# A change to a kernel

A Trainium2 kernel in raw Bass. Each change is traced through the code before it is run; then its result is given, and at the end why.

## The inputs

From the reference program:

~~~python
kernel_name = 'mk_cond_resid_d2_seqx_r4_5b225a'
~~~

The reference program's inputs, by name, type and shape:

~~~text
x: float32 [2, 1024, 256]
cond_1024: float32 [2, 256]
L0_cond_base_layer: float32 [256, 256]
L0_cond_w1: float32 [256, 256]
L0_cond_b1: float32 [256]
L0_cond_w2: float32 [256, 4096]
L0_cond_b2: float32 [4096]
L0_cond_ln_g: float32 [256]
L0_cond_ln_b: float32 [256]
L1_cond_Wx: float32 [256, 256]
L1_cond_Wh: float32 [256, 256]
L1_cond_b: float32 [256]
~~~

## The kernel

This version passes the check below.

~~~python
from contextlib import ExitStack
import numpy as np
import concourse.bass as bass
from concourse import mybir
F32, F16 = mybir.dt.float32, mybir.dt.float16
ACT, ALU = mybir.ActivationFunctionType, mybir.AluOpType
P = 128
NB = 2
T = 1024
D = 256
NM = D // P
RANK = 8
COLS = NM * NB
BLOCK = 32
HALF = BLOCK // 2
NBLOCK = T // BLOCK
SCALE = 256.0
LN_EPS = 1e-5
A, B = 0, 1
def cond_recurrence(nc, x, cond, base, w1, b1, w2, b2, ln_g, ln_b, wx, wh, b, out):
    ctx = ExitStack()
    with ctx:
        def sb(name, shape, dt=F32):
            return ctx.enter_context(nc.sbuf_tensor(name, shape, dt))
        def pb(name, shape, dt=F32):
            return ctx.enter_context(nc.psum_tensor(name, shape, dt))
        def sem(name):
            return ctx.enter_context(nc.semaphore(name))
        ident = sb("ident", [P, P])
        ident16 = sb("ident16", [P, P], F16)
        wh_f = sb("wh_f", [P, NM, D])
        wx_f = sb("wx_f", [P, NM, D])
        base_f = sb("base_f", [P, NM, D])
        w1_f = sb("w1_f", [P, NM, D])
        w2_f = sb("w2_f", [P, NM, 2 * D * RANK])
        wh_s = sb("wh_s", [P, 2, NM, D], F16)
        wx_s = sb("wx_s", [P, 2, NM, D], F16)
        base_s = sb("base_s", [P, 2, NM, D], F16)
        lay_s = sb("lay_s", [P, 2, NB, NM, D], F16)
        b_row = sb("b_row", [1, D])
        b_rest = sb("b_rest", [1, D])
        b_parts = sb("b_parts", [1, 3, D], F16)
        b_w = sb("b_w", [P, D], F16)
        ones = sb("ones", [P, HALF * NB], F16)
        cond_r = sb("cond_r", [NB, D])
        cond_n = sb("cond_n", [NB, D])
        cond_c = sb("cond_c", [P, COLS])
        stats = sb("stats", [NB, 6])
        mv = sb("mv", [NB, 2])
        veps = sb("veps", [NB, 1])
        rstd = sb("rstd", [NB, 2])
        warm = sb("warm", [NB, 1])
        vec_r = sb("vec_r", [3 * NM, P])
        vec_c = sb("vec_c", [P, 3, NM])
        ae = sb("ae", [P, NM, NB])
        hid = sb("hid", [P, NM, NB])
        hid_s = sb("hid_s", [P, NM, 2, NB], F16)
        w2_s = sb("w2_s", [P, 2, NM, 2 * D * RANK], F16)
        b2_q = sb("b2_q", [4, P * RANK])
        ab_f = sb("ab_f", [P, 4, NB, RANK])
        ab_st = sb("ab_st", [P, 4, NB, 4, RANK], F16)
        ab_t = sb("ab_t", [NB * 4 * RANK, 4, P], F16)
        xa_s = sb("xa_s", [NB * 4 * RANK, 2, NB, BLOCK], F16)
        x_in = sb("x_in", [P, P])
        x_f = sb("x_f", [P, BLOCK, NM, NB])
        x_s = sb("x_s", [P, 2, NM, NB, BLOCK], F16)
        y_new = sb("y_new", [P, BLOCK, NM, NB])
        y_cur = sb("y_cur", [P, BLOCK, NM, NB])
        y_s = sb("y_s", [P, 2, BLOCK, NM, NB], F16)
        h_f = sb("h_f", [P, BLOCK, COLS])
        h_pre = sb("h_pre", [P, 2, NM, NB], F16)
        h_rnd = sb("h_rnd", [P, 2, NM, NB], F16)
        h_lo = sb("h_lo", [P, 2, NM, NB], F16)
        o_sum = sb("o_sum", [P, HALF * COLS])
        o_row = sb("o_row", [HALF * COLS, P])
        acc = [pb(f"acc{par}", [P, 512]) for par in range(2)]
        pre = [pb(f"pre{half}", [P, NM, 512]) for half in range(2)]
        p_w = pb("p_w", [P, 512])
        p_f = pb("p_f", [P, 512])
        s_cond, s_vec, s_w1, s_b2, s_base = sem("s_cond"), sem("s_vec"), sem("s_w1"), sem("s_b2"), sem("s_base")
        s_w2 = [sem(f"s_w2_{n}") for n in range(7)]
        s_wh, s_wx, s_b, s_bw = sem("s_wh"), sem("s_wx"), sem("s_b"), sem("s_bw")
        s_ident = sem("s_ident")
        s_ones = sem("s_ones")
        s_hi = sem("s_hi")
        s_split = sem("s_split")
        s_bparts = sem("s_bparts")
        s_var = sem("s_var")
        s_sqrt = sem("s_sqrt")
        s_norm = sem("s_norm")
        s_turn0 = sem("s_turn0")
        s_condc = sem("s_condc")
        s_vecc = sem("s_vecc")
        s_ae = sem("s_ae")
        s_hmm = sem("s_hmm")
        s_hid = sem("s_hid")
        s_hidhi = sem("s_hidhi")
        s_w2hi = sem("s_w2hi")
        s_w2lo = sem("s_w2lo")
        s_abcol = sem("s_abcol")
        s_abst = sem("s_abst")
        s_abt = sem("s_abt")
        s_abts = sem("s_abts")
        s_basehi = sem("s_basehi")
        s_baselo = sem("s_baselo")
        s_xa = sem("s_xa")
        s_xahi = sem("s_xahi")
        s_xas = sem("s_xas")
        s_layhi = sem("s_layhi")
        s_layer = sem("s_layer")
        s_link = sem("s_link")
        s_sum = [sem("s_sumA"), sem("s_sumB")]
        s_presum = [sem("s_presumA"), sem("s_presumB")]
        s_hpre = [sem("s_hpreA"), sem("s_hpreB")]
        s_hrnd = [sem("s_hrndA"), sem("s_hrndB")]
        s_hf = [sem("s_hfA"), sem("s_hfB")]
        s_hlo = [sem("s_hloA"), sem("s_hloB")]
        s_hkeep = [sem("s_hkeepA"), sem("s_hkeepB")]
        s_fill = sem("s_fill")
        s_b2turn, s_b2seed = sem("s_b2turn"), sem("s_b2seed")
        s_xhi0, s_yhi0, s_ylo0, s_yrest = sem("s_xhi0"), sem("s_yhi0"), sem("s_ylo0"), sem("s_yrest")
        s_laysum, s_mark, s_basein = sem("s_laysum"), sem("s_mark"), sem("s_basein")
        s_seed = [sem("s_seed0"), sem("s_seed1")]
        s_xload = sem("s_xload")
        s_xfree = sem("s_xfree")
        s_xturn = sem("s_xturn")
        s_xsplit = sem("s_xsplit")
        s_ymm = sem("s_ymm")
        s_ysplit = sem("s_ysplit")
        s_osum = sem("s_osum")
        s_oturn = sem("s_oturn")
        s_orow = sem("s_orow")
        s_store = sem("s_store")
        s_ofree = sem("s_ofree")
        s_own = sem("s_own")
        W2_LOADS = [(0, 0, P), (1, 0, P), (0, P, 3 * P), (1, P, 3 * P), (0, 3 * P, 4 * P),
                    (1, 3 * P, 3 * P + P // 2), (1, 3 * P + P // 2, 4 * P)]
        W2_PIECES = [(0, 0, 0, P), (1, 0, 1, P), (2, 1, 0, P), (2, 2, 0, P), (3, 1, 1, P), (3, 2, 1, P), (4, 3, 0, P),
                     (5, 3, 1, P // 2), (6, 3, 1, P)]
        def piece(n):
            load, q, k, end = W2_PIECES[n]
            d = slice(end - P // 2 if n >= 7 else 0, end)
            return load, q, k, d, slice((q * P + d.start) * RANK, (q * P + d.stop) * RANK)
        x_rows = x.rearrange("b t (m p) -> t m b p", p=P)
        out_rows = out.rearrange("b t (m p) -> t m b p", p=P)
        cols = lambda ap: ap.rearrange("p t m b -> p (t m b)")
        def take(eng, s, n):
            eng.wait_ge(s, n)
            eng.sem_clear(s)
        PARTS = [(0, 0), (1, 0), (0, 1), (1, 1)]
        LAYER = [(bb, mo, ki, pw, px) for bb in range(NB) for mo in range(NM) for ki in range(NM) for pw, px in PARTS]
        PRODUCTS = [(mo, None, 0, 0) for mo in range(NM)] + [(mo, ki, pw, py) for mo in range(NM) for ki in range(NM)
                                                             for pw, py in PARTS]
        INPUT = sorted(PRODUCTS, key=lambda product: product[0])
        TILES = [(mo, ki) for mo in range(NM) for ki in range(NM)]
        FILL, FIRST_FILL, LAYERS, SEED = 2, 6, 8, 10
        def z_cols(half, u):
            at = (half * (HALF // 2) + u // 2) * COLS
            return slice(at, at + COLS)
        block = ctx.enter_context(nc.Block())
        @block.sync
        def _(sync):
            def load_w2(n):
                k, d0, d1 = W2_LOADS[n]
                part = slice(d0 * RANK, d1 * RANK)
                sync.dma_start(w2_f[:, k, part], w2[k * P:(k + 1) * P, part]).then_inc(s_w2[n], 16)
            sync.dma_start(cond_r[:, :], cond).then_inc(s_cond, 16)
            sync.dma_start(vec_r[2 * NM:3 * NM, :], b1.rearrange("(m p) -> m p", p=P)).then_inc(s_vec, 16)
            load_w2(0)
            sync.dma_start(w1_f[:, :, :], w1.rearrange("(k p) n -> p k n", p=P)).then_inc(s_w1, 16)
            sync.dma_start(b2_q[:, :], b2.rearrange("(q n) -> q n", q=4)).then_inc(s_b2, 16)
            for n in range(1, len(W2_LOADS)):
                load_w2(n)
                if n == 2:
                    sync.dma_start(x_in[:, :], x_rows[0:BLOCK]).then_inc(s_xload, 16)
            sync.dma_start(base_f[:, :, :], base.rearrange("(k p) n -> p k n", p=P)).then_inc(s_base, 16)
            sync.dma_start(wh_f[:, :, :], wh.rearrange("(k p) n -> p k n", p=P)).then_inc(s_wh, 16)
            sync.dma_start(wx_f[:, :, :], wx.rearrange("(k p) n -> p k n", p=P)).then_inc(s_wx, 16)
            sync.wait_ge(s_xfree, 1)
            sync.dma_start(x_in[:, :], x_rows[BLOCK:2 * BLOCK]).then_inc(s_xload, 16)
            sync.sem_inc(s_ofree, 1)
            def store(q, t0, more=True):
                sync.wait_ge(s_orow, q + 1)
                sync.dma_start(out_rows[t0], o_row[:, :]).then_inc(s_store, 16)
                sync.wait_ge(s_store, (q + 1) * 16)
                if more:
                    sync.sem_inc(s_ofree, 1)
            with sync.Fori(0, NBLOCK - 2) as i:
                sync.wait_ge(s_xfree, i + 2)
                sync.dma_start(x_in[:, :], x_rows[bass.ds((i + 2) * BLOCK, BLOCK)]).then_inc(s_xload, 16)
                for half in range(2):
                    store(i * 2 + half, bass.ds(i * BLOCK + half * HALF, HALF))
            for q in range(2 * (NBLOCK - 2), 2 * NBLOCK):
                store(q, slice(q * HALF, (q + 1) * HALF), more=q < 2 * NBLOCK - 1)
        @block.gpsimd
        def _(pool):
            nc.gpsimd.memset(ident[:, :], 0.0).then_inc(s_ident, 1)
            nc.gpsimd.memset(ident16[:, :], 0.0).then_inc(s_ident, 1)
            nc.gpsimd.memset(ones[:, :], 1.0).then_inc(s_ones, 1)
            nc.gpsimd.memset(b_w[:, :], 0.0).then_inc(s_ones, 1)
            nc.gpsimd.memset(ab_st[:, :, :, :, :], 0.0).then_inc(s_ones, 1)
            pool.wait_ge(s_ident, 2)
            for e in (ident, ident16):
                nc.gpsimd.affine_select(out=e[:, :], in_=e[:, :], compare_op=ALU.not_equal, fill=1.0,
                                        base=0, pattern=[[-1, P]], channel_multiplier=1).then_inc(s_ident, 1)
            pool.dma_start(b_row[:, :], b.rearrange("(a n) -> a n", a=1)).then_inc(s_b, 16)
            def step(n, ins):
                ins.then_inc(s_bparts, 1)
                pool.wait_ge(s_bparts, n)
            pool.wait_ge(s_b, 16)
            step(1, nc.gpsimd.tensor_scalar(b_row[:, :], b_row[:, :], SCALE, None, ALU.mult))
            step(2, nc.gpsimd.tensor_copy(b_parts[:, 0, :], b_row[:, :]))
            step(3, nc.gpsimd.tensor_sub(b_rest[:, :], b_row[:, :], b_parts[:, 0, :]))
            step(4, nc.gpsimd.tensor_copy(b_parts[:, 1, :], b_rest[:, :]))
            step(5, nc.gpsimd.tensor_sub(b_parts[:, 2, :], b_rest[:, :], b_parts[:, 1, :]))
            pool.wait_ge(s_ones, 2)
            pool.dma_start(b_w[0:3, :], b_parts[0:1, :, :]).then_inc(s_bw, 16)
        @block.tensor
        def _(pe):
            turned = [0]
            def turn_x():
                turned[0] += 1
                pe.wait_ge(s_xload, 16 * turned[0])
                nc.tensor.transpose(p_w[:, 0:P], x_in[:, :], ident[:, :]).then_inc(s_xturn, 1)
            def turn_out(last=False):
                pe.wait_ge(s_osum, 1)
                if not last:
                    pe.sem_clear(s_osum)
                nc.tensor.transpose(p_w[0:HALF * COLS, 0:P], o_sum[:, :], ident[:, :]).then_inc(s_oturn, 1)
            def layer_products(todo):
                py = p_w[:, P:2 * P].rearrange("p (m b t) -> p m b t", m=NM, b=NB)
                for bb, mo, ki, pw, px in todo:
                    last = nc.tensor.matmul(py[:, mo, bb, :], lay_s[:, pw, bb, ki, mo * P:(mo + 1) * P],
                                            x_s[:, px, ki, bb, :], start=(bb, mo, ki, pw, px) == LAYER[0],
                                            stop=True, skip_group_check=True)
                return last
            def input_products(half, todo):
                t = slice(half * HALF, (half + 1) * HALF)
                for mo, ki, pw, py in todo:
                    dst = pre[half][:, mo, 0:HALF * NB]
                    out_channels = slice(mo * P, (mo + 1) * P)
                    if ki is None:
                        last = nc.tensor.matmul(dst, b_w[:, out_channels], ones[:, :], start=True, stop=True,
                                                skip_group_check=True)
                    else:
                        last = nc.tensor.matmul(dst, wx_s[:, pw, ki, out_channels], y_s[:, py, t, ki, :],
                                                start=False, stop=True, skip_group_check=True)
                return last
            def share(todo, n, k):
                return todo[k * n:(k + 1) * n]
            def state_products(todo, h):
                for pw, mo, ki in todo:
                    last = nc.tensor.matmul(pre[A][:, mo, 0:NB], wh_s[:, pw, ki, mo * P:(mo + 1) * P], h[:, 0, ki, :],
                                            start=False, stop=True, skip_group_check=True)
                return last
            def clear_states(half):
                pe.sem_clear(s_hpre[half])
                pe.sem_clear(s_hrnd[half])
            def chain_step(half, u, last=False):
                par = u % 2
                full = acc[par][:, z_cols(half, u)].rearrange("p (m b) -> p m b", b=NB)
                def onto(dst, pw, mo, ki, h):
                    return nc.tensor.matmul(dst, wh_s[:, pw, ki, mo * P:(mo + 1) * P], h[:, par, ki, :],
                                            start=False, stop=True, skip_group_check=True)
                for ki in range(NM):
                    pe.wait_ge(s_hpre[half], NM * u + ki + 1)
                    for mo in range(NM):
                        for pw in range(2):
                            onto(full[:, mo, :], pw, mo, ki, h_pre)
                if not last:
                    pe.wait_ge(s_hrnd[half], u + 1)
                    for mo in range(NM):
                        for ki in range(NM):
                            done = onto(pre[half][:, mo, u * NB:(u + 1) * NB], 0, mo, ki, h_rnd)
                        done.then_inc(s_presum[half], 1)
                pe.wait_ge(s_hlo[half], u + 1)
                for mo, ki in TILES:
                    done = onto(full[:, mo, :], 0, mo, ki, h_lo)
                done.then_inc(s_sum[half], 1)
            def half_steps(half, first=False, last=False):
                for u in range(1 if first else 0, HALF):
                    if SEED <= u < SEED + 2 and not (last and half == B):
                        take(pe, s_seed[u % 2], 1)
                    if first and u < 3:
                        pe.wait_ge(s_seed[u % 2], 1)
                    chain_step(half, u, last=last and half == B and u == HALF - 1)
                    if first and 3 <= u < 5:
                        pe.sem_clear(s_seed[u % 2])
                    if u == 1 and not first:
                        turn_out()
                    fill = u - (FIRST_FILL if first else FILL)
                    if 0 <= fill < 3 and not (last and half == B):
                        if fill == 0 and half == B:
                            take(pe, s_ysplit, 1)
                        if first and fill == 0:
                            pe.wait_ge(s_layer, 2 * NB)
                            pe.wait_ge(s_yrest, 1)
                        filled = input_products(1 - half, share(INPUT, 6, fill))
                        if fill == 2:
                            filled.then_inc(s_fill, 1)
                    if u == 6 and not first:
                        clear_states(1 - half)
                    if u == 7 and not first:
                        pe.sem_clear(s_hlo[1 - half])
                    if half == A and not last:
                        if u == 5:
                            turn_x()
                        if u == LAYERS + 1:
                            take(pe, s_xsplit, 1)
                        if LAYERS < u <= LAYERS + 5:
                            product = layer_products(share(LAYER, 7, u - LAYERS - 1))
                        if u == LAYERS + 5:
                            product.then_inc(s_ymm, 1)
            pe.wait_ge(s_ident, 4)
            pe.wait_ge(s_cond, 16)
            for k in range(NM):
                nc.tensor.transpose(p_w[:, k * NB:(k + 1) * NB], cond_r[:, k * P:(k + 1) * P], ident[0:NB, 0:NB])
            pe.wait_ge(s_vec, 48)
            nc.tensor.transpose(p_w[:, 64:64 + 3 * NM], vec_r[:, :], ident[0:3 * NM, 0:3 * NM]).then_inc(s_turn0, 1)
            pe.wait_ge(s_norm, 1)
            for k in range(NM):
                last = nc.tensor.transpose(acc[0][:, k * NB:(k + 1) * NB], cond_n[:, k * P:(k + 1) * P],
                                           ident[0:NB, 0:NB])
            last.then_inc(s_turn0, 1)
            pe.wait_ge(s_ae, 1)
            pe.wait_ge(s_w1, 16)
            for mo in range(NM):
                for k in range(NM):
                    last = nc.tensor.matmul(p_w[:, 256 + mo * NB:256 + (mo + 1) * NB], w1_f[:, k, mo * P:(mo + 1) * P],
                                            ae[:, k, :], start=k == 0, stop=k == NM - 1)
            last.then_inc(s_hmm, 1)
            pe.wait_ge(s_ones, 3)
            zeros = ab_st[:, :].rearrange("p q b s r -> p (q b s r)")
            for bb in range(NB):
                for k in range(NM):
                    marked = nc.tensor.matmul(pre[B][:, bb, k * D:(k + 1) * D], ident16[:, :], zeros, start=k == 0,
                                              stop=True, skip_group_check=True)
            marked.then_inc(s_mark, 1)
            pe.wait_ge(s_b2, 16)
            for r in range(RANK):
                nc.tensor.transpose(acc[1][:, 64 + 4 * r:64 + 4 * (r + 1)],
                                    b2_q[:, :].rearrange("q (p r) -> q r p", r=RANK)[:, r, :], ident[0:4, 0:4])
            nc.tensor.matmul(acc[0][:, 64:64 + P], ident16[:, :], zeros[:, 0:P],
                             start=True, stop=True, skip_group_check=True).then_inc(s_b2turn, 1)
            pe.wait_ge(s_hid, 1)
            pe.wait_ge(s_b2seed, 1)
            for n in range(len(W2_PIECES)):
                _, q, k, d, part = piece(n)
                if n == 2:
                    turn_x()
                for pw, ready in ((0, s_w2hi), (1, s_w2lo)):
                    pe.wait_ge(ready, n + 1)
                    for r in range(RANK):
                        c = 64 + (q * RANK + r) * 2 * NB
                        w = w2_s[:, pw, k, part].rearrange("p (d r) -> p r d", r=RANK)
                        last = nc.tensor.matmul(acc[0][d, c:c + 2 * NB], w[:, r, :],
                                                hid_s[:, k].rearrange("p s b -> p (s b)"),
                                                start=False, stop=True, skip_group_check=True)
            last.then_inc(s_abcol, 1)
            def turn_ab(side, bank):
                for k in range(NM):
                    q = 2 * side + k
                    done = nc.tensor.matmul(pre[A][0:NB * 4 * RANK, bank, k * P:(k + 1) * P],
                                            ab_st[:, q].rearrange("p b s r -> p (b s r)"), ident16[:, :],
                                            start=k == 0, stop=True, skip_group_check=True)
                done.then_inc(s_abt, 1)
            py = p_w[:, P:2 * P].rearrange("p (m c) -> p m c", m=NM)
            pe.wait_ge(s_xsplit, 1)
            pe.wait_ge(s_baselo, 1)
            for mo in range(NM):
                for ki in range(NM):
                    for pw, px in PARTS:
                        nc.tensor.matmul(py[:, mo, :], base_s[:, pw, ki, mo * P:(mo + 1) * P],
                                         x_s[:, px, ki, :, :].rearrange("p b t -> p (b t)"),
                                         start=mo + ki + pw + px == 0, stop=True, skip_group_check=True)
            pe.wait_ge(s_abst, 1)
            turn_ab(1, 0)
            pe.wait_ge(s_abst, 2)
            for bb in range(NB):
                rows = slice(bb * 4 * RANK, (bb + 1) * 4 * RANK)
                for ki in range(NM):
                    for px in range(2):
                        xa = nc.tensor.matmul(acc[1][rows, bb * BLOCK:(bb + 1) * BLOCK],
                                              ab_st[:, ki, bb].rearrange("p s r -> p (s r)"), x_s[:, px, ki, bb, :],
                                              start=ki + px == 0, stop=True, skip_group_check=True)
            xa.then_inc(s_xa, 1)
            turn_ab(0, 1)
            pe.sem_clear(s_xsplit)
            pe.wait_ge(s_abts, 1)
            pe.wait_ge(s_xas, 1)
            for mo in range(NM):
                for px in range(2):
                    product = nc.tensor.matmul(py[:, mo, :], ab_t[:, 2 + mo, :],
                                               xa_s[:, px, :, :].rearrange("p b t -> p (b t)"),
                                               start=False, stop=True, skip_group_check=True)
            product.then_inc(s_ymm, 1)
            for par in range(2):
                nc.tensor.matmul(acc[par][:, 0:HALF * COLS], ident16[:, :], ident16[:, 0:HALF * COLS], start=True,
                                 stop=True, skip_group_check=True)
            pe.wait_ge(s_abts, 2)
            pe.wait_ge(s_bw, 16)
            input_products(A, [product for product in INPUT if product[1] is None])
            pe.wait_ge(s_hi, 2)
            pe.wait_ge(s_hpre[A], NM)
            state_products([(0, mo, ki) for mo, ki in TILES], h_pre)
            pe.wait_ge(s_hlo[A], 1)
            state_products([(0, mo, ki) for mo, ki in TILES], h_lo)
            pe.wait_ge(s_split, 3)
            state_products([(1, mo, 0) for mo in range(NM)], h_pre)
            pe.wait_ge(s_yhi0, 1)
            input_products(A, [product for product in INPUT if product[1] is not None and product[3] == 0])
            pe.wait_ge(s_ylo0, 1)
            input_products(A, [product for product in INPUT if product[1] is not None and product[3] == 1])
            pe.wait_ge(s_split, 4)
            for mo in range(NM):
                state_products([(1, mo, 1)], h_pre).then_inc(s_presum[A], 1)
            pe.wait_ge(s_basein, 1)
            for bb in range(NB):
                rows = slice(bb * 4 * RANK, (bb + 1) * 4 * RANK)
                for k in range(NM):
                    product = nc.tensor.matmul(pre[B][:, bb, k * D:(k + 1) * D], ab_t[rows, k, :],
                                               ab_t[rows, 2:4, :].rearrange("p k d -> p (k d)"), start=False,
                                               stop=True, skip_group_check=True)
                product.then_inc(s_laysum, 1)
            half_steps(A, first=True)
            for _ in range(NBLOCK - 2):
                half_steps(B)
                half_steps(A)
            half_steps(B)
            half_steps(A, last=True)
            half_steps(B, last=True)
            turn_out(last=True)
        @block.scalar
        def _(act):
            def give_pre(n, m, src, func, scale):
                nc.scalar.activation(h_pre[:, n % 2, m, :], src, func, scale=scale).then_inc(s_hpre[(n // HALF) % 2], 1)
            def give_h(n, src, func, scale, rounded=True, final=False):
                half = (n // HALF) % 2
                if not final:
                    nc.scalar.activation(p_f[:, 0:COLS], src, func, scale=scale).then_inc(s_hf[half], 1)
                if rounded:
                    nc.scalar.activation(h_rnd[:, n % 2].rearrange("p m b -> p (m b)"), src, func,
                                         scale=scale).then_inc(s_hrnd[half], 1)
                nc.scalar.activation(h_f[:, (n - 1) % BLOCK, :], src, func, scale=scale).then_inc(s_hkeep[half], 1)
            def layer_high(bb, k):
                act.wait_ge(s_laysum, bb + 1)
                nc.scalar.copy(lay_s[:, 0, bb, k, :], pre[B][:, bb, k * D:(k + 1) * D]).then_inc(s_layhi, 1)
            def first_step():
                act.wait_ge(s_seed[0], 1)
                for m in range(NM):
                    give_pre(1, m, pre[A][:, m, 0:NB], ACT.Tanh, 1.0 / SCALE)
                src = pre[A][:, :, 0:NB]
                nc.scalar.activation(p_f[:, 0:COLS].rearrange("p (m b) -> p m b", b=NB), src, ACT.Tanh,
                                     scale=1.0 / SCALE).then_inc(s_hf[A], 1)
                nc.scalar.activation(h_f[:, 0, :].rearrange("p (m b) -> p m b", b=NB), src, ACT.Tanh,
                                     scale=1.0 / SCALE).then_inc(s_hkeep[A], 1)
                nc.scalar.activation(h_rnd[:, 1], src, ACT.Tanh, scale=1.0 / SCALE).then_inc(s_hrnd[A], 1)
            def half_block(half, first=False, last=False):
                for u in range(1 if first else 0, HALF):
                    final = last and u == HALF - 1
                    n = half * HALF + u + 1
                    if not final:
                        for m in range(NM):
                            act.wait_ge(s_presum[half], NM * u + m + 1)
                            give_pre(n, m, pre[half][:, m, u * NB:(u + 1) * NB], ACT.Tanh, 1.0 / SCALE)
                    act.wait_ge(s_sum[half], u if first else u + 1)
                    give_h(n, acc[u % 2][:, z_cols(half, u)], ACT.Tanh, 1.0 / SCALE,
                           rounded=not (last and u >= HALF - 2), final=final)
                    if u == 1 and not first:
                        act.sem_clear(s_presum[1 - half])
                        act.sem_clear(s_sum[1 - half])
                    if first and u < NM * NB:
                        layer_high(u // NM, u % NM)
                    if first and u == 6:
                        act.wait_ge(s_yrest, 1)
                        nc.scalar.copy(y_cur[:, :, :, :].rearrange("p t m b -> p (t m b)"),
                                       y_new[:, :, :, :].rearrange("p t m b -> p (t m b)"))
            for n, v in enumerate((ln_g, ln_b)):
                act.dma_start(vec_r[n * NM:(n + 1) * NM, :], v.rearrange("(m p) -> m p", p=P)).then_inc(s_vec, 16)
            act.wait_ge(s_var, 1)
            nc.scalar.activation(rstd[:, 1:2], veps[:, :], ACT.Sqrt).then_inc(s_sqrt, 1)
            nc.scalar.activation(warm[:, :], veps[:, :], ACT.Gelu)
            def w2_high(n):
                load, q, k, d, part = piece(n)
                act.wait_ge(s_w2[load], 16)
                nc.scalar.copy(w2_s[:, 0, k, part], w2_f[:, k, part]).then_inc(s_w2hi, 1)
            w2_high(0)
            act.wait_ge(s_hmm, 1)
            act.wait_ge(s_vecc, 1)
            for m in range(NM):
                for dst in (hid_s[:, m, 0, :], hid[:, m, :]):
                    last = nc.scalar.activation(dst, p_w[:, 256 + m * NB:256 + (m + 1) * NB], ACT.Gelu, bias=vec_c[:, 2, m:m + 1])
            last.then_inc(s_hidhi, 1)
            def high(dst, src, s):
                act.wait_ge(s, 16)
                nc.scalar.activation(dst[:, 0].rearrange("p k n -> p (k n)"),
                                     src[:, :, :].rearrange("p k n -> p (k n)"), ACT.Copy,
                                     scale=SCALE).then_inc(s_hi, 1)
            for n in range(1, len(W2_PIECES)):
                w2_high(n)
                if n == 5:
                    act.wait_ge(s_xturn, 1)
                    nc.scalar.copy(cols(x_f[:, :, :, :]), p_w[:, 0:P]).then_inc(s_xfree, 1)
                    nc.scalar.copy(x_s[:, 0], p_w[:, 0:P].rearrange("p (t m b) -> p m b t", m=NM, b=NB)).then_inc(s_xhi0, 1)
            act.wait_ge(s_base, 16)
            nc.scalar.copy(base_s[:, 0].rearrange("p k n -> p (k n)"),
                           base_f[:, :, :].rearrange("p k n -> p (k n)")).then_inc(s_basehi, 1)
            act.wait_ge(s_condc, 1)
            for m in range(NM):
                give_pre(0, m, cond_c[:, m * NB:(m + 1) * NB], ACT.Copy, 1.0)
            give_h(0, cond_c[:, :], ACT.Copy, 1.0)
            high(wx_s, wx_f, s_wx)
            high(wh_s, wh_f, s_wh)
            act.wait_ge(s_mark, 1)
            for bb in range(NB):
                placed = nc.scalar.copy(pre[B][:, bb, :], base_f[:, :, :].rearrange("p k n -> p (k n)"))
            placed.then_inc(s_basein, 1)
            for n, side in enumerate((1, 0)):
                act.wait_ge(s_abt, n + 1)
                nc.scalar.copy(ab_t[:, 2 * side:2 * side + 2, :].rearrange("p q d -> p (q d)"),
                               pre[A][0:NB * 4 * RANK, n, 0:NM * P]).then_inc(s_abts, 1)
            first_step()
            layer_high(0, 0)
            half_block(A, first=True)
            for _ in range(NBLOCK - 2):
                half_block(B)
                half_block(A)
            half_block(B)
            half_block(A)
            half_block(B, last=True)
        @block.vector
        def _(dve):
            px = p_w[:, 0:P].rearrange("p (t m b) -> p m b t", m=NM, b=NB)
            turned = [1]
            def keep_x():
                turned[0] += 1
                dve.wait_ge(s_xturn, turned[0])
                nc.vector.tensor_copy(cols(x_f[:, :, :, :]), p_w[:, 0:P]).then_inc(s_xfree, 1)
            def split_x_high():
                nc.vector.tensor_copy(x_s[:, 0], px).then_inc(s_own, 1)
            def split_x_low():
                dve.wait_ge(s_own, 1)
                nc.vector.tensor_sub(x_s[:, 1], px, x_s[:, 0]).then_inc(s_xsplit, 1)
            def finish_y():
                take(dve, s_ymm, 1)
                py = p_w[:, P:2 * P].rearrange("p (m b t) -> p t m b", m=NM, b=NB)
                nc.vector.scalar_tensor_tensor(y_new[:, :, :, :], x_f[:, :, :, :], 2.0, py,
                                               ALU.mult, ALU.add).then_inc(s_own, 1)
            def split_y_high():
                dve.wait_ge(s_own, 2)
                nc.vector.tensor_copy(cols(y_s[:, 0]), cols(y_new[:, :, :, :])).then_inc(s_own, 1)
            def split_y_low():
                take(dve, s_own, 3)
                nc.vector.tensor_sub(cols(y_s[:, 1]), cols(y_new[:, :, :, :]), cols(y_s[:, 0])).then_inc(s_ysplit, 1)
            def keep_y():
                nc.vector.tensor_copy(cols(y_cur[:, :, :, :]), cols(y_new[:, :, :, :])).then_inc(s_own, 1)
                take(dve, s_own, 1)
            def sum_out(half):
                steps = slice(half * HALF, (half + 1) * HALF)
                nc.vector.tensor_add(o_sum[:, :], cols(y_cur[:, steps]),
                                     h_f[:, steps, :].rearrange("p t c -> p (t c)")).then_inc(s_osum, 1)
            def row_out(last=False):
                dve.wait_ge(s_oturn, 1)
                dve.wait_ge(s_ofree, 1)
                if not last:
                    dve.sem_clear(s_oturn)
                    dve.sem_clear(s_ofree)
                nc.vector.tensor_copy(o_row[:, :], p_w[0:HALF * COLS, 0:P]).then_inc(s_orow, 1)
            def seed(half, par):
                early = pre[half][:, :, 0:HALF * NB].rearrange("p m (t q b) -> p t q m b", q=2, b=NB)[:, :, par]
                at = half * (HALF // 2) * COLS
                full = acc[par][:, at:at + (HALF // 2) * COLS].rearrange("p (t m b) -> p t m b", m=NM, b=NB)
                nc.vector.tensor_copy(full, early).then_inc(s_seed[par], 1)
            def chain_step(half, u):
                par = u % 2
                dve.wait_ge(s_hf[half], u + 1)
                nc.vector.tensor_sub(h_lo[:, par].rearrange("p m b -> p (m b)"), p_f[:, 0:COLS],
                                     h_pre[:, par].rearrange("p m b -> p (m b)")).then_inc(s_hlo[half], 1)
            def layer_low(bb, k):
                dve.wait_ge(s_layhi, NM * (bb + 1))
                nc.vector.tensor_sub(lay_s[:, 1, bb, k, :], pre[B][:, bb, k * D:(k + 1) * D],
                                     lay_s[:, 0, bb, k, :]).then_inc(s_layer, 1)
            def half_steps(half, first=False, last=False):
                for u in range(1 if first else 0, HALF):
                    chain_step(half, u)
                    if first and u == 1:
                        y_high0(B)
                        dve.wait_ge(s_yhi0, 2)
                        y_low0(B, s_yrest)
                    if first and 2 <= u < 2 + 2 * NB:
                        layer_low((u - 2) // NM, (u - 2) % NM)
                    if not first:
                        if u == 0:
                            dve.wait_ge(s_hkeep[half], 1)
                            sum_out(1 - half)
                        if u == 1:
                            dve.sem_clear(s_hf[1 - half])
                            dve.sem_clear(s_hkeep[1 - half])
                        if u == 2 and half == A:
                            keep_y()
                        if u == 3:
                            row_out()
                    if SEED - 1 <= u < SEED + 1 and not (last and half == B):
                        if u == SEED - 1:
                            take(dve, s_fill, 1)
                        dve.wait_ge(s_hkeep[half], u + 1)
                        seed(1 - half, (u - 1) % 2)
                    if half == B and not last and u == 0:
                        split_y_low()
                    if half == B or last:
                        continue
                    if u == 6:
                        keep_x()
                    if u == 7:
                        split_x_high()
                    if u == LAYERS:
                        split_x_low()
                    if u == LAYERS + 6:
                        finish_y()
                    if u == LAYERS + 7:
                        split_y_high()
            def y_new0(half):
                t = slice(half * HALF, (half + 1) * HALF)
                py = p_w[:, P:2 * P].rearrange("p (m b t) -> p t m b", m=NM, b=NB)
                return nc.vector.scalar_tensor_tensor(y_new[:, t], x_f[:, t], 2.0, py[:, t], ALU.mult, ALU.add)
            def y_high0(half):
                t = slice(half * HALF, (half + 1) * HALF)
                nc.vector.tensor_copy(cols(y_s[:, 0, t]), cols(y_new[:, t])).then_inc(s_yhi0, 1)
            def y_low0(half, done):
                t = slice(half * HALF, (half + 1) * HALF)
                nc.vector.tensor_sub(cols(y_s[:, 1, t]), cols(y_new[:, t]), cols(y_s[:, 0, t])).then_inc(done, 1)
            count = [0]
            def linked(ins):
                count[0] += 1
                ins.then_inc(s_link, 1)
                dve.wait_ge(s_link, count[0])
            nc.vector.memset(acc[1][0:NB * 4 * RANK, 0:NB * BLOCK], 0.0)
            dve.wait_ge(s_cond, 16)
            linked(nc.vector.bn_stats(stats[:, :], cond_r[:, :]))
            linked(nc.vector.bn_aggr(mv[:, :], stats[:, :]))
            linked(nc.vector.tensor_scalar(veps[:, :], mv[:, 1:2], LN_EPS, None, ALU.add))
            dve.sem_inc(s_var, 1)
            dve.wait_ge(s_sqrt, 1)
            linked(nc.vector.reciprocal(rstd[:, 0:1], rstd[:, 1:2]))
            linked(nc.vector.tensor_scalar(rstd[:, 1:2], rstd[:, 0:1], rstd[:, 0:1], veps[:, 0:1], ALU.mult, ALU.mult))
            linked(nc.vector.tensor_scalar(rstd[:, 1:2], rstd[:, 1:2], -0.5, 1.5, ALU.mult, ALU.add))
            linked(nc.vector.tensor_mul(rstd[:, 0:1], rstd[:, 0:1], rstd[:, 1:2]))
            nc.vector.tensor_scalar(cond_n[:, :], cond_r[:, :], mv[:, 0:1], rstd[:, 0:1],
                                    ALU.subtract, ALU.mult).then_inc(s_norm, 1)
            dve.wait_ge(s_turn0, 1)
            nc.vector.tensor_copy(cond_c[:, :], p_w[:, 0:COLS]).then_inc(s_condc, 1)
            nc.vector.tensor_copy(vec_c[:, :, :].rearrange("p v m -> p (v m)"),
                                  p_w[:, 64:64 + 3 * NM]).then_inc(s_vecc, 1)
            dve.wait_ge(s_vecc, 1)
            dve.wait_ge(s_turn0, 2)
            for k in range(NM):
                last = nc.vector.tensor_scalar(ae[:, k, :], acc[0][:, k * NB:(k + 1) * NB], vec_c[:, 0, k:k + 1],
                                               vec_c[:, 1, k:k + 1], ALU.mult, ALU.add)
            last.then_inc(s_ae, 1)
            def w2_low(n):
                load, q, k, d, part = piece(n)
                dve.wait_ge(s_w2hi, n + 1)
                nc.vector.tensor_sub(w2_s[:, 1, k, part], w2_f[:, k, part], w2_s[:, 0, k, part]).then_inc(s_w2lo, 1)
            w2_low(0)
            dve.wait_ge(s_b2turn, 1)
            pab = acc[0][:, 64:64 + 4 * RANK * 2 * NB].rearrange("p (c s b) -> p s b c", s=2, b=NB)
            b2_c = acc[1][:, 64:64 + 4 * RANK].rearrange("p (r q) -> p q r", q=4)
            for bb in range(NB):
                seeded = nc.vector.tensor_copy(pab[:, 1, bb].rearrange("p (q r) -> p q r", r=RANK), b2_c)
            seeded.then_inc(s_b2seed, 1)
            dve.wait_ge(s_hidhi, 1)
            nc.vector.tensor_sub(hid_s[:, :, 1, :], hid[:, :, :], hid_s[:, :, 0, :]).then_inc(s_hid, 1)
            def low(dst, src, k, n):
                dve.wait_ge(s_hi, n)
                nc.vector.scalar_tensor_tensor(dst[:, 1, k, :], src[:, k, :], SCALE, dst[:, 0, k, :],
                                               ALU.mult, ALU.subtract).then_inc(s_split, 1)
            for n in range(1, len(W2_PIECES)):
                w2_low(n)
                if n == 5:
                    dve.wait_ge(s_xhi0, 1)
                    nc.vector.tensor_sub(x_s[:, 1], px, x_s[:, 0]).then_inc(s_xsplit, 1)
            dve.wait_ge(s_basehi, 1)
            nc.vector.tensor_sub(base_s[:, 1].rearrange("p k n -> p (k n)"), base_f[:, :, :].rearrange("p k n -> p (k n)"),
                                 base_s[:, 0].rearrange("p k n -> p (k n)")).then_inc(s_baselo, 1)
            chain_step(A, 0)
            low(wx_s, wx_f, 0, 1)
            dve.wait_ge(s_abcol, 1)
            for bb in range(NB):
                last = nc.vector.tensor_reduce(ab_f[:, :, bb, :], pab[:, :, bb].rearrange("p s (q r) -> p q r s", r=RANK),
                                               mybir.AxisListType.X, ALU.add)
            linked(last)
            for side, hi, lo in ((1, slice(0, 4, 2), slice(1, 4, 2)), (0, slice(0, 2), slice(2, 4))):
                q = slice(2 * side, 2 * side + 2)
                st = ab_st[:, q].rearrange("p q b s r -> p (q b) s r")
                full = ab_f[:, q].rearrange("p q b r -> p (q b) r").unsqueeze(2).broadcast_to([P, 2 * NB, 2, RANK])
                linked(nc.vector.tensor_copy(st[:, :, hi, :], full))
                nc.vector.tensor_sub(st[:, :, lo, :], full, st[:, :, hi, :]).then_inc(s_abst, 1)
            low(wx_s, wx_f, 1, 1)
            dve.wait_ge(s_xa, 1)
            xa = acc[1][0:NB * 4 * RANK, 0:NB * BLOCK].rearrange("p (b t) -> p b t", b=NB)
            linked(nc.vector.tensor_copy(xa_s[:, 0], xa))
            nc.vector.tensor_sub(xa_s[:, 1], xa, xa_s[:, 0]).then_inc(s_xas, 1)
            low(wh_s, wh_f, 0, 2)
            dve.wait_ge(s_ymm, 1)
            linked(y_new0(A))
            y_high0(A)
            dve.wait_ge(s_yhi0, 1)
            y_low0(A, s_ylo0)
            low(wh_s, wh_f, 1, 2)
            y_new0(B).then_inc(s_link, 1)
            dve.sem_clear(s_ymm)
            dve.wait_ge(s_presum[A], NM)
            for par in (1, 0):
                seed(A, par)
            dve.wait_ge(s_link, count[0] + 1)
            half_steps(A, first=True)
            for _ in range(NBLOCK - 2):
                half_steps(B)
                half_steps(A)
            half_steps(B)
            half_steps(A, last=True)
            half_steps(B, last=True)
            dve.wait_ge(s_hkeep[A], 1)
            sum_out(B)
            row_out(last=True)
def kernel(x, cond_1024, L0_cond_base_layer, L0_cond_w1, L0_cond_b1, L0_cond_w2, L0_cond_b2, L0_cond_ln_g,
           L0_cond_ln_b, L1_cond_Wx, L1_cond_Wh, L1_cond_b):
    import concourse.bacc as bacc
    from concourse.bass_utils import run_bass_kernel_spmd
    ins = dict(x=x, cond=cond_1024, base=L0_cond_base_layer, w1=L0_cond_w1, b1=L0_cond_b1, w2=L0_cond_w2,
               b2=L0_cond_b2, ln_g=L0_cond_ln_g, ln_b=L0_cond_ln_b, wx=L1_cond_Wx, wh=L1_cond_Wh, b=L1_cond_b)
    nc = bacc.Bacc("TRN2", target_bir_lowering=False, num_devices=1)
    arrays, args = {}, {}
    for name, a in ins.items():
        a = np.ascontiguousarray(a)
        arrays[f"{name}_dram"] = a
        args[name] = nc.dram_tensor(f"{name}_dram", a.shape, mybir.dt.from_np(a.dtype), kind="ExternalInput").ap()
    args["out"] = nc.dram_tensor("out_dram", (NB, T, D), F32, kind="ExternalOutput").ap()
    cond_recurrence(nc, **args)
    r = run_bass_kernel_spmd(nc, [arrays], core_ids=[0])
    return r.results[0]["out_dram"]
~~~

## The check

Each version is built for the chip and then run in the instruction-level simulator with its race detector on. The run must end, and the outputs must be finite and agree with the reference within bounds. A version can fail by a data race, a semaphore race, a deadlock, NaN or inf, wrong values, a read of memory that it has not written, or a refusal by the build. The simulator fills memory that was never written with NaN and refuses most reads of bytes that still belong to an earlier tile.

## Change 1, to the kernel above

~~~diff
--- before.py
+++ after.py
@@ -78,7 +78,7 @@
         p_w = pb("p_w", [P, 512])
         p_f = pb("p_f", [P, 512])
         s_cond, s_vec, s_w1, s_b2, s_base = sem("s_cond"), sem("s_vec"), sem("s_w1"), sem("s_b2"), sem("s_base")
-        s_w2 = [sem(f"s_w2_{n}") for n in range(7)]
+        s_w2 = [sem(f"s_w2_{n}") for n in range(4 * NM)]
         s_wh, s_wx, s_b, s_bw = sem("s_wh"), sem("s_wx"), sem("s_b"), sem("s_bw")
         s_ident = sem("s_ident")
         s_ones = sem("s_ones")
@@ -133,14 +133,10 @@
         s_store = sem("s_store")
         s_ofree = sem("s_ofree")
         s_own = sem("s_own")
-        W2_LOADS = [(0, 0, P), (1, 0, P), (0, P, 3 * P), (1, P, 3 * P), (0, 3 * P, 4 * P),
-                    (1, 3 * P, 3 * P + P // 2), (1, 3 * P + P // 2, 4 * P)]
-        W2_PIECES = [(0, 0, 0, P), (1, 0, 1, P), (2, 1, 0, P), (2, 2, 0, P), (3, 1, 1, P), (3, 2, 1, P), (4, 3, 0, P),
-                     (5, 3, 1, P // 2), (6, 3, 1, P)]
-        def piece(n):
-            load, q, k, end = W2_PIECES[n]
-            d = slice(end - P // 2 if n >= 7 else 0, end)
-            return load, q, k, d, slice((q * P + d.start) * RANK, (q * P + d.stop) * RANK)
+        W2_PIECES = [(q, k) for q in range(4) for k in range(NM)]
+        W2_PARTS = [(q, k, 0, P) for q, k in W2_PIECES[:-1]] + [(3, 1, 0, P // 2), (3, 1, P // 2, P)]
+        def columns(q, d0=0, d1=P):
+            return slice((q * P + d0) * RANK, (q * P + d1) * RANK)
         x_rows = x.rearrange("b t (m p) -> t m b p", p=P)
         out_rows = out.rearrange("b t (m p) -> t m b p", p=P)
         cols = lambda ap: ap.rearrange("p t m b -> p (t m b)")
@@ -153,6 +149,7 @@
                                                              for pw, py in PARTS]
         INPUT = sorted(PRODUCTS, key=lambda product: product[0])
         TILES = [(mo, ki) for mo in range(NM) for ki in range(NM)]
+        LAYER_SHARE = (0, 8, 13, 18, 25, 32)
         FILL, FIRST_FILL, LAYERS, SEED = 2, 6, 8, 10
         def z_cols(half, u):
             at = (half * (HALF // 2) + u // 2) * COLS
@@ -161,17 +158,16 @@
         @block.sync
         def _(sync):
             def load_w2(n):
-                k, d0, d1 = W2_LOADS[n]
-                part = slice(d0 * RANK, d1 * RANK)
-                sync.dma_start(w2_f[:, k, part], w2[k * P:(k + 1) * P, part]).then_inc(s_w2[n], 16)
+                q, k = W2_PIECES[n]
+                sync.dma_start(w2_f[:, k, columns(q)], w2[k * P:(k + 1) * P, columns(q)]).then_inc(s_w2[n], 16)
             sync.dma_start(cond_r[:, :], cond).then_inc(s_cond, 16)
             sync.dma_start(vec_r[2 * NM:3 * NM, :], b1.rearrange("(m p) -> m p", p=P)).then_inc(s_vec, 16)
+            sync.dma_start(b2_q[:, :], b2.rearrange("(q n) -> q n", q=4)).then_inc(s_b2, 16)
             load_w2(0)
             sync.dma_start(w1_f[:, :, :], w1.rearrange("(k p) n -> p k n", p=P)).then_inc(s_w1, 16)
-            sync.dma_start(b2_q[:, :], b2.rearrange("(q n) -> q n", q=4)).then_inc(s_b2, 16)
-            for n in range(1, len(W2_LOADS)):
+            for n in range(1, len(W2_PIECES)):
                 load_w2(n)
-                if n == 2:
+                if n == 3:
                     sync.dma_start(x_in[:, :], x_rows[0:BLOCK]).then_inc(s_xload, 16)
             sync.dma_start(base_f[:, :, :], base.rearrange("(k p) n -> p k n", p=P)).then_inc(s_base, 16)
             sync.dma_start(wh_f[:, :, :], wh.rearrange("(k p) n -> p k n", p=P)).then_inc(s_wh, 16)
@@ -308,13 +304,23 @@
                         if u == LAYERS + 1:
                             take(pe, s_xsplit, 1)
                         if LAYERS < u <= LAYERS + 5:
-                            product = layer_products(share(LAYER, 7, u - LAYERS - 1))
+                            begin, end = LAYER_SHARE[u - LAYERS - 1:u - LAYERS + 1]
+                            product = layer_products(LAYER[begin:end])
                         if u == LAYERS + 5:
                             product.then_inc(s_ymm, 1)
             pe.wait_ge(s_ident, 4)
             pe.wait_ge(s_cond, 16)
             for k in range(NM):
                 nc.tensor.transpose(p_w[:, k * NB:(k + 1) * NB], cond_r[:, k * P:(k + 1) * P], ident[0:NB, 0:NB])
+            pe.wait_ge(s_b2, 16)
+            for r in range(RANK):
+                nc.tensor.transpose(acc[1][:, 64 + 4 * r:64 + 4 * (r + 1)],
+                                    b2_q[:, :].rearrange("q (p r) -> q r p", r=RANK)[:, r, :], ident[0:4, 0:4])
+            pe.wait_ge(s_ones, 3)
+            zeros = ab_st[:, :].rearrange("p q b s r -> p (q b s r)")
+            for k in range(NM):
+                nc.tensor.matmul(pre[B][:, 0, k * D:(k + 1) * D], ident16[:, :], zeros, start=k == 0,
+                                 stop=True, skip_group_check=True)
             pe.wait_ge(s_vec, 48)
             nc.tensor.transpose(p_w[:, 64:64 + 3 * NM], vec_r[:, :], ident[0:3 * NM, 0:3 * NM]).then_inc(s_turn0, 1)
             pe.wait_ge(s_norm, 1)
@@ -323,37 +329,29 @@
                                            ident[0:NB, 0:NB])
             last.then_inc(s_turn0, 1)
             pe.wait_ge(s_ae, 1)
+            nc.tensor.matmul(acc[0][:, 64:64 + P], ident16[:, :], zeros[:, 0:P],
+                             start=True, stop=True, skip_group_check=True).then_inc(s_b2turn, 1)
+            for k in range(NM):
+                marked = nc.tensor.matmul(pre[B][:, 1, k * D:(k + 1) * D], ident16[:, :], zeros, start=k == 0,
+                                          stop=True, skip_group_check=True)
+            marked.then_inc(s_mark, 1)
             pe.wait_ge(s_w1, 16)
             for mo in range(NM):
                 for k in range(NM):
                     last = nc.tensor.matmul(p_w[:, 256 + mo * NB:256 + (mo + 1) * NB], w1_f[:, k, mo * P:(mo + 1) * P],
                                             ae[:, k, :], start=k == 0, stop=k == NM - 1)
             last.then_inc(s_hmm, 1)
-            pe.wait_ge(s_ones, 3)
-            zeros = ab_st[:, :].rearrange("p q b s r -> p (q b s r)")
-            for bb in range(NB):
-                for k in range(NM):
-                    marked = nc.tensor.matmul(pre[B][:, bb, k * D:(k + 1) * D], ident16[:, :], zeros, start=k == 0,
-                                              stop=True, skip_group_check=True)
-            marked.then_inc(s_mark, 1)
-            pe.wait_ge(s_b2, 16)
-            for r in range(RANK):
-                nc.tensor.transpose(acc[1][:, 64 + 4 * r:64 + 4 * (r + 1)],
-                                    b2_q[:, :].rearrange("q (p r) -> q r p", r=RANK)[:, r, :], ident[0:4, 0:4])
-            nc.tensor.matmul(acc[0][:, 64:64 + P], ident16[:, :], zeros[:, 0:P],
-                             start=True, stop=True, skip_group_check=True).then_inc(s_b2turn, 1)
             pe.wait_ge(s_hid, 1)
             pe.wait_ge(s_b2seed, 1)
-            for n in range(len(W2_PIECES)):
-                _, q, k, d, part = piece(n)
+            for n, (q, k) in enumerate(W2_PIECES):
                 if n == 2:
                     turn_x()
                 for pw, ready in ((0, s_w2hi), (1, s_w2lo)):
-                    pe.wait_ge(ready, n + 1)
+                    pe.wait_ge(ready, n + 1 if n < len(W2_PIECES) - 1 else len(W2_PARTS))
                     for r in range(RANK):
                         c = 64 + (q * RANK + r) * 2 * NB
-                        w = w2_s[:, pw, k, part].rearrange("p (d r) -> p r d", r=RANK)
-                        last = nc.tensor.matmul(acc[0][d, c:c + 2 * NB], w[:, r, :],
+                        w = w2_s[:, pw, k, columns(q)].rearrange("p (d r) -> p r d", r=RANK)
+                        last = nc.tensor.matmul(acc[0][:, c:c + 2 * NB], w[:, r, :],
                                                 hid_s[:, k].rearrange("p s b -> p (s b)"),
                                                 start=False, stop=True, skip_group_check=True)
             last.then_inc(s_abcol, 1)
@@ -481,8 +479,9 @@
             nc.scalar.activation(rstd[:, 1:2], veps[:, :], ACT.Sqrt).then_inc(s_sqrt, 1)
             nc.scalar.activation(warm[:, :], veps[:, :], ACT.Gelu)
             def w2_high(n):
-                load, q, k, d, part = piece(n)
-                act.wait_ge(s_w2[load], 16)
+                q, k, d0, d1 = W2_PARTS[n]
+                part = columns(q, d0, d1)
+                act.wait_ge(s_w2[min(n, len(W2_PIECES) - 1)], 16)
                 nc.scalar.copy(w2_s[:, 0, k, part], w2_f[:, k, part]).then_inc(s_w2hi, 1)
             w2_high(0)
             act.wait_ge(s_hmm, 1)
@@ -496,7 +495,7 @@
                 nc.scalar.activation(dst[:, 0].rearrange("p k n -> p (k n)"),
                                      src[:, :, :].rearrange("p k n -> p (k n)"), ACT.Copy,
                                      scale=SCALE).then_inc(s_hi, 1)
-            for n in range(1, len(W2_PIECES)):
+            for n in range(1, len(W2_PARTS)):
                 w2_high(n)
                 if n == 5:
                     act.wait_ge(s_xturn, 1)
@@ -658,23 +657,24 @@
                                                vec_c[:, 1, k:k + 1], ALU.mult, ALU.add)
             last.then_inc(s_ae, 1)
             def w2_low(n):
-                load, q, k, d, part = piece(n)
+                q, k, d0, d1 = W2_PARTS[n]
+                part = columns(q, d0, d1)
                 dve.wait_ge(s_w2hi, n + 1)
                 nc.vector.tensor_sub(w2_s[:, 1, k, part], w2_f[:, k, part], w2_s[:, 0, k, part]).then_inc(s_w2lo, 1)
-            w2_low(0)
             dve.wait_ge(s_b2turn, 1)
             pab = acc[0][:, 64:64 + 4 * RANK * 2 * NB].rearrange("p (c s b) -> p s b c", s=2, b=NB)
             b2_c = acc[1][:, 64:64 + 4 * RANK].rearrange("p (r q) -> p q r", q=4)
             for bb in range(NB):
                 seeded = nc.vector.tensor_copy(pab[:, 1, bb].rearrange("p (q r) -> p q r", r=RANK), b2_c)
             seeded.then_inc(s_b2seed, 1)
+            w2_low(0)
             dve.wait_ge(s_hidhi, 1)
             nc.vector.tensor_sub(hid_s[:, :, 1, :], hid[:, :, :], hid_s[:, :, 0, :]).then_inc(s_hid, 1)
             def low(dst, src, k, n):
                 dve.wait_ge(s_hi, n)
                 nc.vector.scalar_tensor_tensor(dst[:, 1, k, :], src[:, k, :], SCALE, dst[:, 0, k, :],
                                                ALU.mult, ALU.subtract).then_inc(s_split, 1)
-            for n in range(1, len(W2_PIECES)):
+            for n in range(1, len(W2_PARTS)):
                 w2_low(n)
                 if n == 5:
                     dve.wait_ge(s_xhi0, 1)
~~~

### Trace

1. Hunks in order.
 - `s_w2` goes from 7 to 8 semaphores.
 - `W2_LOADS` and `piece` give way to 8 `(q, k)` pieces, 9 `W2_PARTS` and `columns`.
 - `LAYER_SHARE` is added.
 - Sync queue: one load per piece, `b2_q` loaded earlier, first `x_in` load after n = 3.
 - PE steady state: layer products sliced by `LAYER_SHARE`.
 - PE prologue: `b2_q` transposes into `acc[1]` and the zeroing of `pre[B]` bank 0 move before `s_turn0`. The zeroing of `acc[0]` and of `pre[B]` bank 1 moves between `s_ae` and `s_w1`.
 - PE W2 loop: 8 full-width pieces.
 - ACT and DVE: 9 parts each, and `w2_low(0)` moves after the seed copies.

2. Do the loads cover `w2_f`? `columns(q)` is `q*1024:(q+1)*1024`. Four q times two k gives all 4096 columns in both k halves. Each load n increments its own `s_w2[n]` by 16. `w2_high(n)` waits on `s_w2[min(n, 7)]`, so parts 0 to 6 use loads 0 to 6 and parts 7 and 8 both use load 7, piece (3, 1). Part 7 is columns 3072:3584 and part 8 is 3584:4096. The whole region is split into high parts.

3. DVE reads `w2_f` in `w2_low(n)` after `wait_ge(s_w2hi, n + 1)`. The ACT copy that raises it ran after the load's full 16, so the DMA is ordered before the subtraction through ACT.

4. PE waits. For n = 0 both `s_w2hi` and `s_w2lo` need 1. For n = 3 they need 4. For n = 7 they need `len(W2_PARTS)` = 9. Nine increments exist on each side (0 plus 1..8), so the last piece waits for both halves and no wait is unreachable. The column offset `c` runs from 64 to 188 and ends at 192, inside `acc[0]`'s bank and inside the zeroed 64:192. The weight view has 128 columns at stride 8, and the output now always covers 128 partitions.

5. Layer shares. u = 9 slices `LAYER_SHARE[0:2]` = (0, 8), u = 11 gives (13, 18), u = 13 gives (25, 32). `LAYER` has 2·2·2·4 = 32 entries, each issued once in the old order. The one with `start` True is still first, and `s_ymm` rises on the u = 13 product.

6. Could the prologue cycle? PE needs Pool's `s_ident` 4 and `s_ones` 3, the cond, b2 and vec DMAs, then `s_norm`. Pool's three counted memsets wait on nothing. DVE reaches `s_norm` through `s_sqrt` from ACT, which needs only `s_var`. PE then raises `s_turn0` to 2, DVE raises `s_ae`, PE raises `s_b2turn`, and DVE seeds and raises `s_b2seed`. `s_hmm` follows from `s_w1`; ACT's `w2_high(0)` before it needs only load 0. DVE's `w2_low(0)` waits for `s_w2hi` 1, already independent of PE. Then `s_hidhi` and `s_hid` follow.

7. The x turn: ACT blocks at n = 5 on `s_xturn`. PE's `turn_x` at n = 2 needs parts 0 and 1 high and low plus the x load, all before ACT's n = 5. The x DMA is issued ungated after load 3, so this closes without a cycle.

8. `zeros` moved up. `ab_st` has 4·2·4·8 = 256 columns per partition, written by the Pool memset that is the third `s_ones` increment; `wait_ge(s_ones, 3)` precedes the first reader. DVE overwrites `ab_st` only after `s_abcol`, which is after all zero matmuls in PE order.

9. `pre[B]`: bank 0 gets k = 0 with `start` and k = 1 without, as does bank 1 later. `s_mark` sits on the last matmul of bank 1. The Trainium skill's TensorE page says matmuls complete in program order, so `s_mark` covers bank 0 as well. ACT's first write of `pre[B]` follows `wait_ge(s_mark, 1)`.

10. `acc[0]`: cond_n transposes fill columns 0:4; DVE reads them for `ae`, last one raising `s_ae`. The zero matmul with `start=True` comes after `pe.wait_ge(s_ae, 1)`. Its bit clearing harms nothing still accumulating. DVE writes the seed after `s_b2turn`, and PE accumulates into `acc[0]` only after `s_b2seed`. Bits for columns 64:192 are set by the zero matmul, so accumulation adds onto the seed.

11. `p_w`: cond and vec transposes use columns 0:4 and 64:70. DVE copies both before `s_ae`, and the hidden matmuls at 256 follow that wait. ACT's reads end in `s_hidhi`, leading to `s_hid` before `turn_x`.

12. `acc[1]`: DVE opens with `nc.vector.memset(acc[1][0:64, 0:64], 0.0)`, which has no increment. The b2 transposes write `acc[1]` columns 64:96. Formerly `pe.wait_ge(s_norm, 1)` stood before them and ordered the memset. Now only `s_ident`, `s_cond` and `s_b2` do, none raised by DVE. Is this a byte race? Columns 0:64 against 64:96 share no byte, so no. Is it a bank conflict? Same bank and same quadrants, and the PSUM page of the Trainium skill says a conflict needs simultaneous access, disjoint columns included. The memset is 64 elements as DVE's first instruction with no wait. The transposes need two DMAs of roughly 2 µs fixed cost and Pool's memsets plus selects. Overlap is absent on the timeline, though no semaphore guarantees it.

13. Does the new order spoil the memset's values? A transpose's clear touches bits, not data, so zeros in the off-diagonal blocks persist. The `xa` matmuls use `start` in their own quadrants. DVE reads `b2_c` after `s_b2turn`, raised after the transposes in PE order. PE next writes `acc[1]` long after `s_b2seed`.

14. Weighing: W2 bookkeeping, counts, written bits and the progress chain all close. The riskiest new access is the b2 transpose into `acc[1]` against the unsignalled memset. It is closed at byte level by `64 + 4 * r` starting at column 64, and in time by `pe.wait_ge(s_b2, 16)` on a DMA; a detector demanding order for a whole bank would object. The forecast is a pass, with that bank conflict as the main alternative.

Verdict before the run: it passes the check (chance of passing: 66 in 100).

### Result

The version failed with a data race.

~~~text
PsumBankConflict: PSUM bank conflict (core 0): PE WRITE(acc1) and the earlier DVE WRITE(acc1) both use PSUM bank 1, partitions 0-31, and nothing orders them: the earlier instruction is DVE instruction #1 and engine PE is only synchronized with DVE instructions through #0.
Prior Instruction I-32205 : DVE Memset out=[dt.float32@acc1_set:[[512, 64], [1, 64]]] mode=Const constant=0 
Current Instruction I-168 :  PE Matmult wait:S[s_b2]>=16 out=[dt.float32@acc1_set+64:[[512, 128], [1, 4]]] in=[dt.float32@ident_set:[[128, 4], [1, 4]], dt.float32@b2_q_set:[[1024, 4], [8, 128]]] start_tensor_calc=True stop_tensor_calc=True is_transpose=True tile_size=(32, 128) tile_position=(0, 0) 
~~~

## Trying a fix

Step 12 found this pair: the message's DVE Memset on `acc1` columns 0:64 and the PE transpose at `acc1+64`, gated only by `s_b2` >= 16, share bank 1, partitions 0-31. The memset needs its own increment and PE a wait, which keeps the transposes early.

~~~diff
--- before.py
+++ after.py
@@ -110,4 +110,5 @@
         s_layer = sem("s_layer")
         s_link = sem("s_link")
+        s_acczero = sem("s_acczero")
         s_sum = [sem("s_sumA"), sem("s_sumB")]
         s_presum = [sem("s_presumA"), sem("s_presumB")]
@@ -313,4 +314,5 @@
             for k in range(NM):
                 nc.tensor.transpose(p_w[:, k * NB:(k + 1) * NB], cond_r[:, k * P:(k + 1) * P], ident[0:NB, 0:NB])
+            pe.wait_ge(s_acczero, 1)
             pe.wait_ge(s_b2, 16)
             for r in range(RANK):
@@ -634,5 +636,5 @@
                 ins.then_inc(s_link, 1)
                 dve.wait_ge(s_link, count[0])
-            nc.vector.memset(acc[1][0:NB * 4 * RANK, 0:NB * BLOCK], 0.0)
+            nc.vector.memset(acc[1][0:NB * 4 * RANK, 0:NB * BLOCK], 0.0).then_inc(s_acczero, 1)
             dve.wait_ge(s_cond, 16)
             linked(nc.vector.bn_stats(stats[:, :], cond_r[:, :]))
~~~

The memset raises `s_acczero` on completion, and PE waits for it before all eight b2 transposes, so every partition group is ordered. The memset is DVE's first instruction and waits on nothing, so no cycle arises. One semaphore is added, with a single increment. The other moved writes, to `acc[0]` and `pre[B]`, already follow `s_ae` or precede `s_mark`. The remaining risk is a second fault hidden behind this one, which looks small. Chance of passing: 91 in 100.

The patched version passed the check.

The run confirms that ordering the memset before the transposes removes the reported conflict, and that no second fault lay behind it in the check; the patched version was not run on a chip. The patch cures the fault and keeps every reordering of the change. It gives up only a possible overlap of the memset with the transposes. "gated only by `s_b2`" is false: `s_ident` and `s_cond` come first. Moving the transposes back behind `pe.wait_ge(s_norm, 1)` would also order them, but undo their early place.

## Why change 1 failed

The rule that decides the case is the one that the Trainium skill's PSUM page states: two engines are kept apart by semaphore, by bank and 32-partition quadrant, not by address. In the passing kernel `s_norm` supplied that order, since a DVE instruction behind semaphore-linked ones raises it, all later than the memset. On a chip an overlap would raise `PSUM_COLLISION`, and the same page says colliding writes are mostly dropped; whether these two would ever overlap is not run.

The trace in hindsight. Step 12 found the exact pair, the missing increment and the lost protection, then closed it with "Overlap is absent on the timeline, though no semaphore guarantees it". It took a DMA's duration for order, but `pe.wait_ge(s_b2, 16)` is met by a DMA on the sync queue that never waits for DVE. Step 14 repeats the error when it calls the pair closed "in time" by that wait. Its clause about a detector that demands order for a whole bank already described the failure, and still it was ranked below a pass.

Step 13 says the `xa` matmuls use `start` "in their own quadrants". For each `bb` the output is partitions `bb*32` to `bb*32+31`, so that holds, and each writes 32 columns from `bb*32`, which leaves the off-diagonal zeros alone. The counts in steps 2, 4 and 5 recount correctly: 8 loads, 9 parts, 32 layer products.

To carry over. When one engine's work on a PSUM bank is moved ahead of a wait, list every other engine's earlier access to that bank and quadrant, including initial memsets without an increment, and require a semaphore path to each; disjoint columns or a slow DMA wait do not supply one.
